# A change to a kernel

A Trainium2 kernel in Tile. Each change is traced through the code before it is run; then its result is given, and at the end why.

## The inputs

From the reference program:

~~~python
kernel_name = 'mk_decoder_preln_d2_seqx_r4_4db693'
~~~

The reference program's inputs, by name, type and shape:

~~~text
x: float32 [8, 256, 256]
ctx_2048: float32 [8, 256, 512]
itok_Bx1_68_817: int32 [8, 1]
L0_attn_Wq: float32 [256, 256]
L0_attn_bq: float32 [256]
L0_attn_Wk: float32 [256, 256]
L0_attn_bk: float32 [256]
L0_attn_Wv: float32 [256, 256]
L0_attn_bv: float32 [256]
L0_attn_Wo: float32 [256, 256]
L0_attn_bo: float32 [256]
L0_xattn_b: float32 [256]
L0_ffn_gate_w: float32 [256, 8]
L0_ffn_experts: float32 [8, 256, 256]
L1_attn_Wq: float32 [256, 256]
L1_attn_Wk: float32 [256, 256]
L1_attn_Wv: float32 [256, 256]
L1_attn_Wo: float32 [256, 256]
L1_xattn_Wq: float32 [256, 1024]
L1_xattn_Wkv: float32 [512, 2048]
L1_xattn_null_kv: float32 [2, 64]
L1_xattn_Wout: float32 [1024, 256]
L1_xattn_ln_scale: float32 [256]
L1_xattn_ln_bias: float32 [256]
L1_ffn_router_DE: float32 [256, 8]
L1_ffn_w1_eDF: float32 [8, 256, 704]
L1_ffn_w3_eDF: float32 [8, 256, 704]
L1_ffn_w2_eFD: float32 [8, 704, 256]
L1_ffn_ws1_DF: float32 [256, 704]
L1_ffn_ws3_DF: float32 [256, 704]
L1_ffn_ws2_FD: float32 [704, 256]
~~~

## The kernel

This version passes the check below. Parts that the changes do not touch are left out, as marked.

~~~python
import math
from contextlib import ExitStack
from functools import partial
import numpy as np
import concourse.bass as bass
import concourse.tile as tile
from concourse import mybir
from concourse._compat import with_exitstack
from concourse.masks import make_identity
F32 = mybir.dt.float32
BF16 = mybir.dt.bfloat16
I32 = mybir.dt.int32
# ... lines 13 to 15 left out
AX = mybir.AxisListType
PSUM = bass.MemoryType.PSUM
DRAM = bass.MemoryType.DRAM
P = 128
B, S, D = 8, 256, 256
NT = B * S // P
H, HD = 16, 16
HP = 32
CTX = 512
XH, XD = 16, 64
E = 8
# ... lines 27 to 30 left out
SLOTS = NT + E - 1
FIRST = 2 * FF
TILES = NT + E // 2
# ... lines 34 to 40 stand in the diff
    keep = ctx.enter_context(tc.tile_pool(name="keep", bufs=1))
    dram = ctx.enter_context(tc.tile_pool(name="dram", bufs=1, space=DRAM))
    odd_i, filled_i, rare_i = (keep.tile([P, 1], I32, name=n) for n in ("odd_i", "filled_i", "rare_i"))
# ... lines 44 to 58 left out
def beyond(ctx: ExitStack, tc: tile.TileContext, out: bass.AP, pos_i, exp_i, xs, packs, yo, stored):
    nc = tc.nc
    one = ctx.enter_context(tc.tile_pool(name="o1", bufs=1))
    work = ctx.enter_context(tc.tile_pool(name="o2", bufs=2))
    mm = ctx.enter_context(tc.tile_pool(name="omm", bufs=2, space=PSUM))
# ... lines 64 to 69 left out
        ps = mm.tile([P, 2, P], F32, tag="tr", name="tr")
# ... lines 71 to 110 left out
    for j in range(NT):
        was, more = (work.tile([P, D], F32, tag=n, name=n, bufs=4) for n in ("was", "more"))
        get = nc.sync.dma_start(was, ov[j])
        for put in stored:
            tc.add_manual_dep(get.ins, put.ins.name, landed, reason="written above")
# ... lines 116 to 126 left out
):
    nc = tc.nc
    const = ctx.enter_context(tc.tile_pool(name="const", bufs=1))
    small = ctx.enter_context(tc.tile_pool(name="small", bufs=4))
# ... lines 131 to 148 left out
    bs = wa.tile([P, 3, D], F32, name="bias")
# ... lines 150 to 172 left out
    nc.vector.tensor_reduce(
        mask2, ident.rearrange("p (g m d) -> p m g d", g=4, m=2), AX.XY, ALU.add
    )
    dens = const.tile([P, 3, NT, H], F32, name="dens")
# ... lines 177 to 187 left out
    def norm_stats(views, eps, pool, tag):
        n = len(views)
        st = pool.tile([P, 2, 6], F32, tag=f"{tag}st", name=f"{tag}st")
        mv = pool.tile([P, 2, 2], F32, tag=f"{tag}mv", name=f"{tag}mv")
        for i, v in enumerate(views):
            nc.vector.bn_stats(st[:, i, :], v)
            nc.vector.bn_aggr(mv[:, i, :], st[:, i, :])
        ve = pool.tile([P, 2], F32, tag=f"{tag}ve", name=f"{tag}ve")
        nc.vector.tensor_scalar(ve[:, :n], mv[:, :n, 1], eps, None, ALU.add)
        rs = pool.tile([P, 2], F32, tag=f"{tag}rs", name=f"{tag}rs")
        nc.gpsimd.tensor_tensor(rs[:, :n], ve[:, :n], mhalf[:, :n], ALU.pow)
        return mv, rs
    def normed(dst, src, mv, rs, i):
        return nc.vector.tensor_scalar(dst, src, mv[:, i, 0:1], rs[:, i : i + 1], ALU.subtract, ALU.mult)
    def layernorm_T(b, work, mm, bufs=2):
        xn = work.tile([P, 2, D], F32, tag="xn", name="xn", bufs=bufs)
        mv, rs = norm_stats([x[:, 2 * b + t, :] for t in range(2)], 1e-5, small, "ln")
        for t in range(2):
            last = normed(xn[:, t, :], x[:, 2 * b + t, :], mv, rs, t)
        return last, transposed(xn, work, mm, "xnT", bufs=bufs)
# ... lines 208 to 212 left out
    def transposed(rows, work, mm, tag, dst=None, bufs=2):
        ps = mm.tile([P, 2, 2 * P], F32, tag="mm", name="tr")
        for t in range(2):
            for c in range(2):
                nc.tensor.transpose(ps[:, c, t * P : (t + 1) * P], rows[:, t, c * P : (c + 1) * P], ident)
        if dst is None:
            dst = work.tile([P, 2, 2 * P], F32, tag=tag, name=tag, bufs=bufs)
        nc.scalar.copy(dst, ps)
        return dst
# ... lines 222 to 224 left out
        engine.memset(t[:, :, :, HD : HD + 1], 1.0)
        return t
    def put_values(engine_copy, v_pad, t, v):
# ... lines 228 to 235 stand in the diff
            self.kT, self.qm, self.v_pad, self.scale, self.causal, self.bias = kT, qm, v_pad, scale, causal, bias
            self.dens, self.exps = dens, {}
            self.attT = work.tile([P, 2, S], F32, tag="attT", name="attT")
# ... lines 239 to 241 left out
        def scores(self, step):
            c, kt, q0 = self.queries(step)
            n = S - q0
            st = scp.tile([P, 4, 2, S], F32, tag="sc", name="st")
            for r in range(4):
                rows = slice(HP * r, HP * r + HP)
# ... lines 248 to 254 stand in the diff
            pTs = []
            for k in range(2):
                pT = work.tile([P, 2, 2, S], F32, tag="pT", name="pT", bufs=4)
                kb = {} if self.bias is None else {"bias": self.bias[:, kt : kt + 1]}
                nc.scalar.activation(
                    pT[:, :, :, :n], st[:, 2 * k : 2 * k + 2, :, :n], AF.Exp, scale=self.scale, **kb
                )
                if self.causal:
                    nc.gpsimd.affine_select(
                        out=pT[:, :, :, :P],
                        in_=pT[:, :, :, :P],
                        compare_op=ALU.is_ge,
                        fill=0.0,
                        base=0,
                        pattern=[[0, 2], [0, 2], [1, P]],
                        channel_multiplier=-1,
                    )
                pTs.append(pT)
            self.exps[step] = pTs
        def values(self, step):
            c, kt, q0 = self.queries(step)
            if kt == 0:
                self.o, self.begun = op.tile([P, 2, S], F32, tag="o", name="o"), {}
            o, pTs = self.o, self.exps.pop(step)
            for m in range(2):
                for j in range(4):
                    made = nc.tensor.matmul(
                        o[HP * j : HP * j + HP, m, q0:],
                        self.v_pad[:, kt, 8 * c + 2 * j + m, :],
                        pTs[j // 2][:, j % 2, m, : S - q0],
# ... lines 285 to 288 left out
                    if kt == 0 and m == 0:
                        self.begun[j] = made
                    else:
                        tc.add_manual_dep(
# ... lines 293 to 300 stand in the diff
        by_q = work.tile([P, 2, n, HP], F32, tag="by_q", name="by_q")
        nc.vector.transpose(by_q.rearrange("p m n w -> p (m n w)"), o.rearrange("p m q -> p (m q)"))
        r = r.rearrange("p (m n) -> p m n", m=2)
        nc.vector.reciprocal(r, by_q[:, :, :, HD])
        both = work.tile([P, n, 2, HD], F32, tag="both", name="att")
        nc.vector.tensor_tensor(
            both.rearrange("p n m d -> p m n d"),
            by_q[:, :, :, :HD],
            r.unsqueeze(3).to_broadcast([P, 2, n, HD]),
            ALU.mult,
        )
        nc.vector.transpose(dst, both.rearrange("p n m d -> p (n m d)"))
    def rotary(qk, t, layer, work):
        qc = work.tile([P, 2 * H, HD], F32, tag="qc", name="qc")
        nc.vector.tensor_tensor(
            qc,
            qk.rearrange("p (h d) -> p h d", d=HD),
            cos[:, t, :].unsqueeze(1).to_broadcast([P, 2 * H, HD]),
            ALU.mult,
        )
        qs = work.tile([P, 2 * H, HD], F32, tag="qs", name="qs")
        if layer == 0:
            of = "p (h i s) -> p s h i"
            src, dst = qk.rearrange(of, s=2, i=HD // 2), qs.rearrange("p h (i s) -> p s h i", s=2)
            sn = sin0[:, t, :].rearrange("p (i s) -> p s i", s=2)
        else:
            of = "p (h s i) -> p s h i"
            src, dst = qk.rearrange(of, s=2, i=HD // 2), qs.rearrange("p h (s i) -> p s h i", s=2)
            sn = sin1[:, t, :].rearrange("p (s i) -> p s i", s=2)
        for s in range(2):
            nc.vector.tensor_tensor(
                dst[:, s],
                src[:, 1 - s],
                sn[:, s, :].unsqueeze(1).to_broadcast([P, 2 * H, HD // 2]),
                ALU.mult,
            )
        return qc.rearrange("p h d -> p (h d)"), qs.rearrange("p h d -> p (h d)")
    class SelfAttention:
        def __init__(self, b, layer, w, wo, bias, v_pad):
            self.b, self.layer, self.w, self.wo, self.bias, self.v_pad = b, layer, w, wo, bias, v_pad
        def load(self):
            if self.layer == 0 and self.b > 1:
# ... lines 343 to 354 stand in the diff
        def projected(self, ps, t, lo, hi):
            for c in range(2):
                product(ps, self.xnT[:, c, bass.ts(t, P)], self.w[:, c, lo:hi], c == 0, c == 1)
        def heads(self, t):
            qk = mm.tile([P, 2 * D], F32, tag="mm", name="qk")
            self.projected(qk, t, 0, 2 * D)
# ... lines 361 to 367 stand in the diff
            put_values(nc.scalar.copy, self.v_pad, t, v[:, :D])
        def begin(self):
            kT = transposed(self.qkr[:, :, D:], work, mm, "kT")
            qps = mm.tile([P, 2, S], F32, tag="mm", name="qps")
            for t in range(2):
                for c in range(2):
                    nc.tensor.transpose(qps[:, c, bass.ts(t, P)], self.qkr[:, t, bass.ts(c, P)], ident)
# ... lines 375 to 385 stand in the diff
            nc.vector.tensor_tensor(xt, xt, ps, ALU.add)
    kbias = const.tile([P, B, 2], F32, name="kbias")
    mask2a = const.tile([P, B, 2], F32, name="mask2a")
    tokid = const.tile([P, 2], F32, name="tokid")
    def key_tables():
        tok_i = const.tile([P, 2], I32, name="tok_i")
        nc.gpsimd.iota(tok_i, [[P, 2]], base=0, channel_multiplier=1)
        nc.vector.tensor_copy(tokid, tok_i)
        seq = const.tile([P, B], F32, name="seq")
        nc.vector.tensor_copy(seq, seq_i)
        alive = const.tile([P, B], F32, name="alive")
        nc.vector.tensor_scalar(alive, seq, 1.0, None, ALU.is_ge)
        for t in range(2):
            hid = small.tile([P, B], F32, tag="hid", name="hid")
            nc.vector.tensor_scalar(hid, seq, tokid[:, t : t + 1], -1.0e12, ALU.is_le, ALU.mult)
            nc.vector.scalar_tensor_tensor(kbias[:, :, t], hid, keyb[:, t : t + 1], alive, ALU.add, ALU.mult)
        nc.vector.tensor_tensor(
            mask2a,
            mask2.unsqueeze(1).to_broadcast([P, B, 2]),
            alive.unsqueeze(2).to_broadcast([P, B, 2]),
            ALU.mult,
        )
    class CrossAttention:
        def __init__(self, b, v_pad):
            self.b, self.v_pad = b, v_pad
        def load(self):
            self.kT = work.tile([P, 2, S], F32, tag="memk", name="memk")
            nc.sync.dma_start(self.kT, a["ctx_T"][self.b, :D].rearrange("(c p) t -> p c t", p=P))
            self.mem = work.tile([P, 2, D], F32, tag="memv", name="memv")
            nc.sync.dma_start(self.mem, a["ctx_2048"][self.b, :, D:].rearrange("(t p) f -> p t f", p=P))
# ... lines 416 to 427 stand in the diff
            for t in range(2):
                for c in range(2):
                    nc.tensor.transpose(qps[:, c, bass.ts(t, P)], self.xn[:, t, bass.ts(c, P)], ident)
            qm = masked_queries(work, qps, mask2a[:, b, :])
            mine = dens[:, 1, 2 * b : 2 * b + 2]
            self.core = Core(self.kT, qm, self.v_pad, HD**-0.5, False, kbias[:, b, :], mine)
        def out(self):
            b = self.b
            ps = mm.tile([P, 2, D], F32, tag="mm", name="oR")
            for t in range(2):
                for c in range(2):
                    nc.tensor.transpose(ps[:, t, bass.ts(c, P)], self.core.attT[:, c, bass.ts(t, P)], ident)
            xb = x[:, 2 * b : 2 * b + 2, :]
            nc.vector.tensor_tensor(xb, xb, ps, ALU.add)
    first = ExitStack()
    pads = first.enter_context(tc.tile_pool(name="pads", bufs=1))
    padv = [padded_values(pads, f"padv{i}", engine) for i, engine in enumerate((nc.vector, nc.gpsimd))]
    work = first.enter_context(tc.tile_pool(name="aw", bufs=2))
    banks = ExitStack()
    mm = banks.enter_context(tc.tile_pool(name="amm", bufs=3, space=PSUM))
# ... lines 448 to 450 left out
    offset = pads.tile([P, D], F32, name="offset")
    def turn():
        for t in range(2):
            qc, qs = rotary(bs[:, :2, :].rearrange("p i d -> p (i d)"), t, 0, work)
            nc.vector.tensor_tensor(turned[:, t, :], qc, qs, ALU.add)
    def add_up():
        ps = mm.tile([P, 2 * D], F32, tag="mm", name="ps")[:, :D]
        bvw = work.tile([P, 2, P], F32, tag="qc", name="bvw")
        nc.vector.tensor_copy(bvw, bv.unsqueeze(2).to_broadcast([P, 2, P]))
        for c in range(2):
            nc.tensor.matmul(ps, bvw[:, c, :], wo0[:, c, :], start=c == 0, stop=c == 1)
        nc.vector.tensor_tensor(offset, bs[:, 2, :], ps, ALU.add)
    w_exp = ExitStack()
    one = w_exp.enter_context(tc.tile_pool(name="b1", bufs=1, side="right"))
    bwork = w_exp.enter_context(tc.tile_pool(name="b2", bufs=2, side="right"))
# ... lines 466 to 469 left out
    def expert_tables():
# ... lines 471 to 474 left out
        nc.gpsimd.dma_start(xs.rearrange("(s p) d -> p s d", p=P), zero.unsqueeze(1).to_broadcast([P, TILES, D]))
        nc.gpsimd.dma_start(
            ye[COMMON * P :].rearrange("(s p) d -> p s d", p=P), zero.unsqueeze(1).to_broadcast([P, TILES - COMMON, D])
        )
        nc.gpsimd.dma_start(yo.rearrange("(s p) d -> p s d", p=P), zero.unsqueeze(1).to_broadcast([P, TILES - COMMON + 1, D]))
        for e in range(E):
            nc.gpsimd.dma_start(packs[e, FF % P :, 2 * FIRST + FF // P * D :], zero[FF % P :])
    def slot_tables():
        key_i = one.tile([P, E, TOP], I32, name="key_i")
        nc.gpsimd.iota(key_i, [[1, E], [E, TOP]], base=0, channel_multiplier=0)
        key = one.tile([P, S], F32, name="key")
        nc.vector.tensor_copy(key, key_i.rearrange("p e r -> p (e r)"))
        kps = mm.tile([P, 2, 2 * P], F32, tag="mm", name="kps")
        keycol = one.tile([P, 2], F32, name="keycol")
        for h in range(2):
            nc.tensor.transpose(kps[:, h, :P], key[:, bass.ts(h, P)], ident)
        nc.vector.tensor_copy(keycol, kps[:, :, 0])
        for h in range(2):
            nc.vector.tensor_scalar(later[:, h, :], key, keycol[:, h : h + 1], None, ALU.is_gt)
        num_i = one.tile([P, S], I32, name="num_i")
        nc.gpsimd.iota(num_i, [[1, S]], base=0, channel_multiplier=0)
        nc.vector.tensor_copy(num, num_i)
# ... lines 497 to 535 stand in the diff
            nc.tensor.transpose(vps[:, bass.ts(t, P)], gt[:, t].rearrange("p b e -> p (b e)"), ident)
        v = bwork.tile([nb * E, S], F32, tag="v", name="v")
        nc.scalar.copy(v, vps)
        top = bwork.tile([nb * E, 2, TOP], F32, tag="top", name="top")
        place = bwork.tile([nb * E, TOP], U32, tag="place", name="place")
        for r in range(0, TOP, 8):
            nc.vector.max(top[:, 1, r : r + 8], v)
# ... lines 543 to 548 stand in the diff
        idx_row = bwork.tile([P, nb, S], F32, tag="idx_row", name="idx_row")
        nc.sync.dma_start(
            idx_row.rearrange("p b s -> p (b s)"), slots[0:1, :].to_broadcast([P, nb * S])
        )
        by_half = bwork.tile([2 * nb, 2, P], F32, tag="by_half", name="by_half")
        nc.sync.dma_start(by_half, slots.rearrange("k (q s) -> q k s", s=P))
        yield
        cps = mm.tile([P, 2, 2 * nb], F32, tag="mm", name="cps")
        for k in range(2):
            nc.tensor.transpose(cps[:, k, :], by_half[:, k, :], ident[: 2 * nb, : 2 * nb])
        col = bwork.tile([P, 2, 2 * nb], F32, tag="col", name="col")
        nc.vector.tensor_copy(col, cps)
        over = bwork.tile([P, 2 * nb], F32, tag="over", name="over")
        weight = bwork.tile([P, 2 * nb], F32, tag="weight", name="weight")
        apart = mybir.DependencyInfo(mybir.DependencyClass.Sync, mybir.DependencyReason.DATA)
        picks = []
        def picked(b):
            pick = bwork.tile([P, 2, S], F32, tag="pick", name="pick")
            for t in range(2):
                nc.gpsimd.tensor_scalar(pick[:, t, :], idx_row[:, b, :], tokid[:, t : t + 1], None, ALU.is_equal)
            picks.append(pick)
        picked(0)
        yield
        for b in range(nb):
            pick, put = picks[b], bwork.tile([P, 2, S], F32, tag="put", name="put")
            rps = mm.tile([P, 2, S], F32, tag="mm", name="rps")
            for c in range(2):
                for t in range(2):
                    product(rps[:, c, :], xn[:, 2 * b + t, bass.ts(c, P)], pick[:, t, :], t == 0, t == 1)
            rT = bwork.tile([P, 2, S], F32, tag="rT", name="rT")
            rows_made = nc.scalar.copy(rT, rps)
            yield
            y = mm.tile([P, 2, D], F32, tag="mm", name="y")
# ... lines 582 to 591 left out
            for h in range(2):
                q = 2 * b + h
                junk = bwork.tile([P, S], F32, tag="junk", name="junk")
                for made in (
# ... lines 596 to 605 left out
                ):
                    tc.add_manual_dep(made.ins, rows_made.ins.name, apart, reason="one entry's at a time")
# ... lines 608 to 610 left out
            ys = bwork.tile([P, 2, D], F32, tag="ys", name="ys")
# ... lines 612 to 617 left out
            back = mm.tile([P, 2, D], F32, tag="mm", name="back")
# ... lines 619 to 624 left out
    units = []
    for b in range(0, B, 2):
        for i in range(2):
            units.append(SelfAttention(b + i, 0, wqkv0, wo0, (turned, offset), padv[i]))
        for i in range(2):
            units.append(CrossAttention(b + i, padv[i]))
    wqkv1, wo1 = weights("l1_wqkv", 3 * D, None), weights("l1_wo", D, None)
    sin1 = const.tile([P, 2, HD], F32, name="sin1")
    for b in range(B):
        units.append(SelfAttention(b, 1, wqkv1, wo1, None, padv[b % 2]))
    nc8 = XH // 2
    def weights_x():
        w_exp.close()
        wd = ctx.enter_context(tc.tile_pool(name="wd", bufs=1, side="right"))
        wproj = ExitStack()
# ... lines 640 to 658 left out
    def tables_x(wd, wq_x, wout_x, nkrow, nvcol):
        wn = wd.tile([P, 2, 2, XD], F32, name="wn")
        nc.gpsimd.memset(wn, 0.0)
        for k in range(2):
            byk = work.tile([P, XH, XD], F32, tag="pT", name="byk", bufs=4)
            nc.vector.tensor_tensor(
                byk,
                wq_x[:, k, :].rearrange("p (h d) -> p h d", d=XD),
                nkrow.unsqueeze(1).to_broadcast([P, XH, XD]),
                ALU.mult,
            )
            for i in range(2):
                nc.vector.tensor_reduce(
                    wn[:, k, :, HP * i : HP * i + nc8 // 2],
                    byk.rearrange("p (c i g) d -> p i g c d", i=2, g=2)[:, i],
                    AX.X,
# ... lines 675 to 677 left out
        nc.vector.tensor_reduce(own, ident.rearrange("p (g w) -> p g w", g=2), AX.X, ALU.add)
# ... lines 679 to 681 left out
        for c in range(nc8):
            at = HP * (c % 2) + c // 2
            nc.vector.tensor_copy(nvs[:, c, at : at + XD + 1 : XD], own)
        nvw = wd.tile([P, D], F32, name="nvw")
        ps = mm.tile([P, 2, S], F32, tag="mm", name="nvw")
        for c in range(nc8):
            nc.tensor.matmul(ps[:, 0, :], nvs[:, c, :], wout_x[:, c, :], start=c == 0, stop=c == nc8 - 1)
        nc.vector.tensor_copy(nvw, ps[:, 0, :])
        hot = wd.tile([P, nc8, HP], F32, name="hot8")
        nc.gpsimd.memset(hot, 0.0)
# ... lines 692 to 759 stand in the diff
        if n == 2:
            nc.sync.dma_start(wqkv1, a["l1_wqkv"].rearrange("(c p) f -> p c f", p=P))
            nc.sync.dma_start(wo1, a["l1_wo"].rearrange("(c p) f -> p c f", p=P))
            nc.sync.dma_start(sin1, a["sin_halves"].rearrange("(t p) d -> p t d", p=P))
        if n + 2 < len(units):
            units[n + 2].load()
        for k in range(4):
            if k < 3:
# ... lines 768 to 777 stand in the diff
        opening.close()
    wn, nvw, hot8 = tables_x(wd, wq_x, wout_x, nkrow, nvcol)
    order.close()
    for t in range(2):
        units[-1].out(t)
    first.close()
    banks.close()
    banks = ExitStack()
    mm = banks.enter_context(tc.tile_pool(name="xmm", bufs=3, space=PSUM))
# ... lines 787 to 804 left out
    w_s = ExitStack()
# ... lines 806 to 809 left out
    def load_router():
        router = pool_s.tile([P, 2, E], F32, name="router")
        nc.gpsimd.dma_start(router, a["L1_ffn_router_DE"].rearrange("(c p) e -> p c e", p=P))
        shared.update(router=router, xnT=pool_s.tile([P, 2, B * S], F32, name="xnTe"))
# ... lines 814 to 817 left out
    def hidden(mid, first, n, pair, silu):
        for i in range(NFC):
# ... lines 820 to 827 left out
            yield nc.vector.tensor_tensor(mid[:fw, i, :n], sl, h3, ALU.mult)
    def hidden_shared(q, pair, silu):
        def first(h, lo):
            for c in range(2):
                nc.tensor.matmul(
                    h, shared["ws13"][:, c, lo : lo + P], shared["xnT"][:, c, bass.ts(q, 2 * S)], start=c == 0, stop=c == 1
# ... lines 834 to 838 left out
        for dst, p, q in ((t1, b12, b11), (t2, b22, t1), (t3, b22, b12), (t4, b21, t2)):
            nc.vector.tensor_tensor(dst, p, q, ALU.subtract)
        return b11, b21, b22, t4, t1, t2, t3
    def hidden_seven(q, of_w, sx, mm, pair, spare):
        mid, xnT, lo = shared["mid_s"][q % 2], shared["xnT"], 2 * S * q
# ... lines 844 to 851 left out
        def chunks(first, n):
# ... lines 853 to 858 left out
            def product_of(which, bank, fresh):
                for k in range(n):
                    made = nc.tensor.matmul(
# ... lines 862 to 874 left out
            zb = mm.tile([P, 2 * S], F32, tag="mm", name="hz")[:, : n * S]
# ... lines 876 to 915 left out
        ht = mm.tile([P, 2 * S], F32, tag="mm", name="ht")
# ... lines 917 to 925 left out
    def routed_norm(b, work):
        xn = work.tile([P, 2, D], F32, tag="y", name="xne", bufs=1)
        mv, rs = norm_stats([x[:, 2 * b + t, :] for t in range(2)], 1e-5, small, "ln")
# ... lines 929 to 936 left out
        ps = mm.tile([P, 2, D], F32, tag="mm", name="sc")
# ... lines 938 to 964 left out
        nc.gpsimd.memset(tile_of("at", E + 1, 2)[:, 0, :], 0.0)
# ... lines 966 to 982 left out
    def counted():
        hotf = route["hot"].rearrange("p j e -> p (j e)")
        counts = op.tile([P, 2 * NT * E + 1], F32, tag="o", name="counts")
# ... lines 986 to 989 left out
        nc.vector.tensor_copy(route["run"][:, NT // 2 :, :].rearrange("p j e -> p (j e)"), counts[:, :n])
        nc.vector.tensor_copy(route["before"].rearrange("p j e -> p (j e)"), counts[:, n : 2 * n])
        nc.vector.tensor_scalar(route["odd"], counts[:, 2 * n :], P - 0.5, None, ALU.is_lt)
    def null_cross_attention(phase):
        work = phase.enter_context(tc.tile_pool(name="d2", bufs=2))
        wsum = wproj.enter_context(tc.tile_pool(name="wsum", bufs=1, side="right"))
        scale = XD**-0.5
# ... lines 997 to 999 left out
                ps = mm.tile([P, 2, S], F32, tag="mm", name="fm")
# ... lines 1001 to 1082 left out
            zb = mm.tile([P, 2 * S], F32, tag="mm", name=f"{name}z")
# ... lines 1084 to 1100 left out
        def vals(v, ctxT):
            for t in range(2):
                for hh in range(0, XH, 8):
                    ps = mm.tile([P, 8, XD], F32, tag="mm", name="vps")
                    lo = (XH + hh) * XD
                    for cc in range(CTX // P):
                        product(
                            ps.rearrange("p h d -> p (h d)"),
                            ctxT[:, cc, bass.ts(t, P)],
                            wkv_x[:, cc, lo : lo + 8 * XD],
                            cc == 0,
                            cc == CTX // P - 1,
                        )
                    nc.scalar.copy(v[:, t, hh : hh + 8, :], ps)
        def null_key(xnT):
            nps = mm.tile([P, 2, S], F32, tag="mm", name="nps")
# ... lines 1117 to 1121 left out
        def weighted(kT, v, qT):
# ... lines 1123 to 1137 left out
            def sums(c, both):
                for g in range(2):
                    at = XD * g + HP * (c % 2)
# ... lines 1141 to 1157 left out
                o = mm.tile([P, 2, S], F32, tag="mm", name="ox")
# ... lines 1159 to 1175 left out
        def reciprocals(b, den, en):
# ... lines 1177 to 1180 left out
            rs = work.tile([P, nc8, S], F32, tag="rs", name="rs", bufs=1)
            for g in range(2):
                for i in range(2):
                    at = XD * g + HP * i
# ... lines 1185 to 1212 left out
        def outward(b, oT, en):
            y = work.tile([P, 2, D], F32, tag="y", name="yx", bufs=1)
            ps = mm.tile([P, 2, D], F32, tag="mm", name="wo")
# ... lines 1216 to 1221 left out
            mv, rs = norm_stats([y[:, t, :] for t in range(2)], 1e-6, small, "lx")
            for t in range(2):
                xt = x[:, 2 * b + t, :]
# ... lines 1225 to 1236 left out
        _, xnT = layernorm_T(0, work, mm, 1)
# ... lines 1238 to 1247 left out
        order = ExitStack()
        for b in range(B):
# ... lines 1250 to 1253 left out
            if more:
                _, xnT = layernorm_T(b + 1, work, mm, 1)
# ... lines 1256 to 1258 left out
            else:
# ... lines 1260 to 1264 left out
                sums = phase.enter_context(tc.tile_pool(name="sums", bufs=1, side="right"))
# ... lines 1266 to 1306 left out
        with tc.manual_schedule(engines={mybir.EngineType.PE, mybir.EngineType.DVE}):
            for i, _ in enumerate(quarter(1)):
                if i == 0:
                    xn = routed_norm(B - 1, work)
# ... lines 1311 to 1319 left out
    def token_experts(phase):
        one = phase.enter_context(tc.tile_pool(name="e1", bufs=1))
        work = phase.enter_context(tc.tile_pool(name="e2", bufs=2))
        wts = phase.enter_context(tc.tile_pool(name="e3", bufs=4))
        mm = phase.enter_context(tc.tile_pool(name="emm", bufs=4, space=PSUM))
# ... lines 1325 to 1332 left out
            ps = mm.tile([P, 2 * D], F32, tag="mm", name="out")[:, :D]
# ... lines 1334 to 1340 left out
        def joined(q, mid, i):
            xt = x[:, 4 * q + i, :]
            nc.vector.tensor_tensor(xt, xt, outward(mid, ws2, i * P), ALU.add)
# ... lines 1344 to 1349 left out
        order = ExitStack()
        order.enter_context(tc.manual_schedule(engines={mybir.EngineType.PE, mybir.EngineType.DVE}))
# ... lines 1352 to 1355 left out
        run, spare, half = route["run"], route["sums"], NT // 2
        for d in (1, 2, 4, 8):
# ... lines 1358 to 1360 left out
            run, spare = spare, run
# ... lines 1362 to 1370 left out
        tiles = one.tile([P, 2 * E], F32, name="tiles")
# ... lines 1372 to 1374 left out
        at = route["at"]
# ... lines 1376 to 1380 left out
        begin = one.tile([P, 2, E], F32, name="begin")
# ... lines 1382 to 1392 left out
        nc.vector.tensor_tensor(place, rank_in, route["before"], ALU.add)
# ... lines 1394 to 1446 left out
        def rows(t):
            xr = work.tile([P, D], F32, tag="xr", name="xr", bufs=4)
            get = nc.gpsimd.dma_start(xr, xs[bass.ts(t, P), :])
            for put in puts:
                tc.add_manual_dep(get.ins, put.ins.name, landed, reason="a tile's rows come from any token")
            return xr
# ... lines 1453 to 1467 left out
            ps = mm.tile([P, 2, 2 * P], F32, tag="mm", name="xrp")
# ... lines 1469 to 1486 left out
            ps = mm.tile([P, 2 * D], F32, tag="mm", name="out")[:, :D]
# ... lines 1488 to 1521 left out
        with tc.manual_schedule(engines={mybir.EngineType.PE, mybir.EngineType.SP}):
# ... lines 1523 to 1526 left out
        with tc.manual_schedule(engines={mybir.EngineType.PE}):
# ... lines 1528 to 1537 left out
        with tc.issue_after(last.ins), tc.manual_schedule(engines={mybir.EngineType.DVE}):
# ... lines 1539 to 1553 left out
def general(ctx: ExitStack, tc: tile.TileContext, a: dict, out: bass.AP):
    nc = tc.nc
    const = ctx.enter_context(tc.tile_pool(name="const", bufs=1))
    small = ctx.enter_context(tc.tile_pool(name="small", bufs=4))
# ... lines 1558 to 1626 left out
    def norm_stats(views, eps, pool, tag):
        n = len(views)
        st = pool.tile([P, 2, 6], F32, tag=f"{tag}st", name=f"{tag}st")
        mv = pool.tile([P, 2, 2], F32, tag=f"{tag}mv", name=f"{tag}mv")
        for i, v in enumerate(views):
            nc.vector.bn_stats(st[:, i, :], v)
            nc.vector.bn_aggr(mv[:, i, :], st[:, i, :])
        ve = pool.tile([P, 2], F32, tag=f"{tag}ve", name=f"{tag}ve")
        nc.vector.tensor_scalar(ve[:, :n], mv[:, :n, 1], eps, None, ALU.add)
        rs = pool.tile([P, 2], F32, tag=f"{tag}rs", name=f"{tag}rs")
        nc.gpsimd.tensor_tensor(rs[:, :n], ve[:, :n], mhalf[:, :n], ALU.pow)
        return mv, rs
    def normed(dst, src, mv, rs, i):
        nc.vector.tensor_scalar(dst, src, mv[:, i, 0:1], rs[:, i : i + 1], ALU.subtract, ALU.mult)
    def layernorm_T(b, work, mm):
        xn = work.tile([P, 2, D], F32, tag="xn", name="xn")
        mv, rs = norm_stats([x[:, 2 * b + t, :] for t in range(2)], 1e-5, small, "ln")
# ... lines 1644 to 1646 left out
    def transposed(rows, work, mm, tag, dst=None):
        ps = mm.tile([P, 2, 2 * P], F32, tag="mm", name="tr")
        for t in range(2):
            for c in range(2):
                nc.tensor.transpose(ps[:, c, t * P : (t + 1) * P], rows[:, t, c * P : (c + 1) * P], ident)
        if dst is None:
            dst = work.tile([P, 2, 2 * P], F32, tag=tag, name=tag)
        nc.scalar.copy(dst, ps)
        return dst
# ... lines 1656 to 1664 left out
        ps = ps_pool.tile([P, 4, P], F32, tag="mm", name="hT")
# ... lines 1666 to 1669 left out
    def attention(pad, shift, v_aug, scale, causal, pools):
        work, mm, smp, stp, op = pools
# ... lines 1672 to 1702 left out
        q0 = P if causal else 0
        n = 2 * S - q0
        def scores(h):
            c, rows = h // 4, slice(HP * (h % 4), HP * (h % 4) + shift + 1)
            st = stp.tile([P, 2 * S], F32, tag="st", name="st")
            pT = work.tile([P, 2 * S], F32, tag="pT", name="pT", bufs=4)
            nc.tensor.matmul(st[:, :S], kT[rows, c, :P], qT[rows, c, :], start=True, stop=not causal)
            if causal:
                nc.tensor.matmul(st[:, :P], identb, mask_kq, start=False, stop=True)
            nc.tensor.matmul(st[:, S:n], kT[rows, c, P:], qT[rows, c, q0:], start=True, stop=not causal)
            if causal:
                nc.tensor.matmul(st[:, S:n], identb, mask_kq, start=False, stop=True)
            nc.scalar.activation(pT[:, :n], st[:, :n], AF.Exp, scale=scale)
            return pT
        def values(h, pT):
            for t in range(2):
                tiles = range(t + 1) if causal else range(2)
                for kt in tiles:
                    at = kt * S + t * P - (q0 if kt else 0)
# ... lines 1722 to 1739 left out
    def self_attention(b, layer, w, wo, bias, pad, pools):
        work, mm = pools[:2]
        _, xnT = layernorm_T(b, work, mm)
        v_aug = work.tile([P, 2, H, HD + 1], F32, tag="v_aug", name="v_aug")
        nc.gpsimd.memset(v_aug[:, :, :, HD : HD + 1], 1.0)
        for t in range(2):
# ... lines 1746 to 1753 left out
            qk = mm.tile([P, 2 * D], F32, tag="mm", name="qk")
            projected(qk, 0, 2 * D)
            v = mm.tile([P, 2 * D], F32, tag="mm", name="v")
            projected(v[:, :D], 2 * D, 3 * D)
            nc.scalar.copy(v_aug[:, t, :, :HD], v[:, :D].rearrange("p (h d) -> p h d", d=HD))
            qc = work.tile([P, 2 * H, HD], F32, tag="qc", name="qc")
# ... lines 1760 to 1765 left out
            qs = work.tile([P, 2 * H, HD], F32, tag="qs", name="qs")
# ... lines 1767 to 1786 left out
        attT = transposed(att, work, mm, "attT")
        for t in range(2):
            ps = mm.tile([P, 2 * D], F32, tag="mm", name="ao")[:, :D]
# ... lines 1790 to 1808 left out
    def cross_attention(b, pad, pools):
        work, mm = pools[:2]
# ... lines 1811 to 1814 left out
        mv, rs = norm_stats([x[:, 2 * b + t, :] for t in range(2)], 1e-5, small, "ln")
        for t in range(2):
            heads = mem[:, t, :].rearrange("p (s h d) -> p s h d", s=2, d=HD)
# ... lines 1818 to 1834 left out
    with ExitStack() as phase:
        pads = phase.enter_context(tc.tile_pool(name="pads0", bufs=1))
# ... lines 1837 to 1850 left out
    def chosen_experts(phase):
        one = phase.enter_context(tc.tile_pool(name="b1", bufs=1))
        work = phase.enter_context(tc.tile_pool(name="b2", bufs=2))
        mm = phase.enter_context(tc.tile_pool(name="bmm", bufs=2, space=PSUM))
        acc = phase.enter_context(tc.tile_pool(name="bacc", bufs=2, space=PSUM))
        yps = phase.enter_context(tc.tile_pool(name="by", bufs=2, space=PSUM))
        sums = phase.enter_context(tc.tile_pool(name="bs", bufs=2, space=PSUM))
        xn = one.tile([P, NT, D], F32, name="xnb")
        lg = sums.tile([P, NT, E], F32, tag="sum", name="lg")
        for b in range(B):
            mv, rs = norm_stats([x[:, 2 * b + t, :] for t in range(2)], 1e-5, small, "ln")
            for t in range(2):
                normed(xn[:, 2 * b + t, :], x[:, 2 * b + t, :], mv, rs, t)
            xnT = transposed(xn[:, 2 * b : 2 * b + 2, :], work, mm, "xnT")
# ... lines 1865 to 1871 left out
        gt = one.tile([P, 2, B, E], F32, name="gt")
        for it in range(8):
            cs = sums.tile([P, B, E], F32, tag="sum", name="cs")
            for t in range(2):
                nc.tensor.matmul(cs, ones, g[:, :, t, :], start=t == 0, stop=t == 1)
            rc = work.tile([P, B, E], F32, tag="rc", name="rc")
            nc.vector.reciprocal(rc, cs)
            nc.vector.tensor_tensor(g, g, rc.unsqueeze(2).to_broadcast([P, B, 2, E]), ALU.mult)
            rsum = work.tile([P, B, 2], F32, tag="rsum", name="rsum")
            nc.vector.tensor_reduce(rsum, g, AX.X, ALU.add)
            rr = work.tile([P, B, 2], F32, tag="rr", name="rr")
# ... lines 1883 to 1898 left out
        slots = dram.tile([2, B * S], F32, name="slots")
# ... lines 1900 to 1913 left out
        key = one.tile([P, S], F32, name="key")
        nc.vector.tensor_copy(key, key_i.rearrange("p e r -> p (e r)"))
        kps = mm.tile([P, 2, 2 * P], F32, tag="mm", name="kps")
# ... lines 1917 to 1949 left out
            rps = mm.tile([P, 2, S], F32, tag="mm", name="rps")
# ... lines 1951 to 1979 left out
    with ExitStack() as phase:
        pads = phase.enter_context(tc.tile_pool(name="pads1", bufs=1))
# ... lines 1982 to 1988 left out
        work = phase.enter_context(tc.tile_pool(name="d2", bufs=2))
        mm = phase.enter_context(tc.tile_pool(name="dmm", bufs=2, space=PSUM))
        smp = phase.enter_context(tc.tile_pool(name="dsm", bufs=2, space=PSUM))
        stp = phase.enter_context(tc.tile_pool(name="dst", bufs=2, space=PSUM))
# ... lines 1993 to 2044 left out
                    ps = mm.tile([P, 2, S], F32, tag="mm", name="fm")
# ... lines 2046 to 2061 left out
                    ps = mm.tile([P, 8, XD], F32, tag="mm", name="vps")
# ... lines 2063 to 2077 left out
                ns = mm.tile([P, 2 * S], F32, tag="mm", name="ns")[:, :XH]
# ... lines 2079 to 2092 left out
            tps = mm.tile([P, 4 * S], BF16, tag="mm", name="tps")
# ... lines 2094 to 2098 left out
            nps = mm.tile([P, 2 * S], F32, tag="mm", name="nps")[:, :S]
# ... lines 2100 to 2143 left out
                on = work.tile([P, 2, P], F32, tag="on", name="on")
                for t in range(2):
                    divided(on[:, t, :], o[:, t], 2, XD)
                ops = mm.tile([P, 2 * S], F32, tag="mm", name="ops")[:, :S]
# ... lines 2148 to 2152 left out
                ps = mm.tile([P, 2 * D], F32, tag="mm", name="wo")[:, :D]
# ... lines 2154 to 2166 left out
    def token_experts(phase):
        one = phase.enter_context(tc.tile_pool(name="e1", bufs=1))
        work = phase.enter_context(tc.tile_pool(name="e2", bufs=2))
        wts = phase.enter_context(tc.tile_pool(name="e3", bufs=2))
        mm = phase.enter_context(tc.tile_pool(name="emm", bufs=2, space=PSUM))
        hp = phase.enter_context(tc.tile_pool(name="eh", bufs=2, space=PSUM))
        sums = phase.enter_context(tc.tile_pool(name="es", bufs=1, space=PSUM))
# ... lines 2174 to 2188 left out
        xn = one.tile([P, NT, D], F32, name="xne")
        xnT = one.tile([P, 2, B * S], F32, name="xnTe")
# ... lines 2191 to 2225 left out
        counts = sums.tile([P, 2, NT, E], F32, tag="count", name="counts")
        count, before = counts[:, 0], counts[:, 1]
# ... lines 2228 to 2360 left out
~~~

## The check

Each version is built for the chip and then run in the instruction-level simulator with its race detector on. The run must end, and the outputs must be finite and agree with the reference within bounds. A version can fail by a data race, a semaphore race, a deadlock, NaN or inf, wrong values, a read of memory that it has not written, or a refusal by the build. The simulator fills memory that was never written with NaN and refuses most reads of bytes that still belong to an earlier tile. Tile gives a tile its slot at its first write; tiles of one tag take their slots in the order in which the code first writes them, while other ready work may be reordered; a deadlock over slots is found when the kernel is built. The race detector takes semaphore waits and drains, with what follows from them, as order. Queue order serves between TensorE's matmuls and transposes, except in the row-tile case below; on another engine it does not order a compute instruction's write after an earlier compute instruction's read, whatever the distance. It also counts as data races, when nothing orders them, two engines on one PSUM bank and 32-partition quadrant, reads included; two matmuls from different row tiles of one tiling mode into one bank and quadrant; and two Pool instructions in which different Q7 cores both read or both write the same 16 partitions, the cores being counted from each operand's start partition. A wait on an engine's compute instruction covers its earlier compute instructions. Most reads of SBUF or PSUM bytes last written under another tensor's name are refused, padding included.

## Change 1, to the kernel above

~~~diff
--- before.py
+++ after.py
@@ -34,7 +34,7 @@
 COMMON = NT + 1
 PAIRED = NT - E // 2
 NEG = -1.0e30
-SOON = 60
+PINNED = {mybir.EngineType.PE, mybir.EngineType.DVE, mybir.EngineType.Activation}
 @with_exitstack
 def decoder(ctx: ExitStack, tc: tile.TileContext, a: dict, out: bass.AP):
     nc = tc.nc
@@ -228,8 +228,8 @@
         engine_copy(v_pad[:, t, :, :HD], v.rearrange("p (h d) -> p h d", d=HD))
     def masked_queries(work, ps, masks):
         qm = work.tile([P, 2, 2, S], F32, tag="qm", name="qm")
-        nc.vector.tensor_scalar(qm[:, :, 0, :], ps, masks[:, 0:1], None, ALU.mult)
-        nc.scalar.activation(qm[:, :, 1, :], ps, AF.Copy, scale=masks[:, 1:2])
+        nc.vector.tensor_scalar(qm[:, 0], ps, masks[:, 0:1], None, ALU.mult)
+        nc.scalar.activation(qm[:, 1], ps, AF.Copy, scale=masks[:, 1:2])
         return qm
     class Core:
         def __init__(self, kT, qm, v_pad, scale, causal, bias, dens):
@@ -248,7 +248,7 @@
                 nc.tensor.matmul(
                     st[:, r, :, :n],
                     self.kT[rows, c, bass.ts(kt, P)],
-                    self.qm[rows, c, :, q0:],
+                    self.qm[rows, :, c, q0:],
                     start=True,
                     stop=True,
                 )
@@ -293,8 +293,7 @@
                             made.ins, self.begun[j].ins.name, after, reason="it clears the bank's marks"
                         )
             if kt:
-                with tc.high_priority(offset=SOON):
-                    divided_T(self.attT[:, c, :], o, self.dens[:, c, :])
+                divided_T(self.attT[:, c, :], o, self.dens[:, c, :])
     after = mybir.DependencyInfo(mybir.DependencyClass.NoSync, mybir.DependencyReason.DATA)
     def divided_T(dst, o, r):
         n = S // HP
@@ -343,12 +342,12 @@
                 load_x(self.b)
             if self.layer == 1:
                 pack(self.b)
+        def stats(self):
+            self.mv, self.rs = norm_stats([x[:, 2 * self.b + t, :] for t in range(2)], 1e-5, small, "ln")
         def norm(self):
-            with tc.high_priority(offset=SOON):
-                self.xn = work.tile([P, 2, D], F32, tag="xn", name="xn")
-                mv, rs = norm_stats([x[:, 2 * self.b + t, :] for t in range(2)], 1e-5, small, "ln")
-                for t in range(2):
-                    self.head = normed(self.xn[:, t, :], x[:, 2 * self.b + t, :], mv, rs, t)
+            self.xn = work.tile([P, 2, D], F32, tag="xn", name="xn")
+            for t in range(2):
+                self.head = normed(self.xn[:, t, :], x[:, 2 * self.b + t, :], self.mv, self.rs, t)
         def rows(self):
             self.xnT = transposed(self.xn, work, mm, "xnT")
             self.qkr = work.tile([P, 2, 2 * D], F32, tag="qkr", name="qkr")
@@ -361,7 +360,11 @@
             qc, qs = rotary(qk, t, self.layer, work)
             if self.bias is not None:
                 nc.gpsimd.tensor_tensor(qc, qc, self.bias[0][:, t, :], ALU.add)
-            (nc.vector if t else nc.gpsimd).tensor_tensor(self.qkr[:, t, :], qc, qs, ALU.add)
+            if not t:
+                nc.gpsimd.tensor_tensor(self.qkr[:, t, :], qc, qs, ALU.add)
+            self.parts = qc, qs
+        def joined(self):
+            nc.vector.tensor_tensor(self.qkr[:, 1, :], *self.parts, ALU.add)
         def vals(self, t):
             v = mm.tile([P, 2 * D], F32, tag="mm", name="v")
             self.projected(v[:, :D], t, 2 * D, 3 * D)
@@ -375,11 +378,14 @@
             qm = masked_queries(work, qps, mask2)
             mine = dens[:, 2 * self.layer, 2 * self.b : 2 * self.b + 2]
             self.core = Core(kT, qm, self.v_pad, 1.0 / math.sqrt(HD), self.layer == 1, None, mine)
+        def biased(self):
+            if self.bias is not None:
+                for t in range(2):
+                    xt = x[:, 2 * self.b + t, :]
+                    nc.gpsimd.tensor_tensor(xt, xt, self.bias[1], ALU.add)
         def out(self, t):
             b, attT = self.b, self.core.attT
             xt = x[:, 2 * b + t, :]
-            if self.bias is not None:
-                nc.gpsimd.tensor_tensor(xt, xt, self.bias[1], ALU.add)
             ps = mm.tile([P, 2 * D], F32, tag="mm", name="ao")[:, :D]
             for c in range(2):
                 product(ps, attT[:, c, bass.ts(t, P)], self.wo[:, c, :], c == 0, c == 1)
@@ -416,12 +422,12 @@
         def vals(self):
             for t in range(2):
                 put_values(nc.gpsimd.tensor_copy, self.v_pad, t, self.mem[:, t, :])
+        def stats(self):
+            self.mv, self.rs = norm_stats([x[:, 2 * self.b + t, :] for t in range(2)], 1e-5, small, "ln")
         def norm(self):
-            with tc.high_priority(offset=SOON):
-                self.xn = work.tile([P, 2, D], F32, tag="xn", name="xnx")
-                mv, rs = norm_stats([x[:, 2 * self.b + t, :] for t in range(2)], 1e-5, small, "ln")
-                for t in range(2):
-                    normed(self.xn[:, t, :], x[:, 2 * self.b + t, :], mv, rs, t)
+            self.xn = work.tile([P, 2, D], F32, tag="xn", name="xnx")
+            for t in range(2):
+                normed(self.xn[:, t, :], x[:, 2 * self.b + t, :], self.mv, self.rs, t)
         def begin(self):
             b = self.b
             qps = mm.tile([P, 2, S], F32, tag="mm", name="qpsx")
@@ -497,39 +503,35 @@
     def chosen_experts(b0, nb):
         xn = bwork.tile([P, 2 * nb, D], F32, tag="xnb", name="xnb")
         g = bwork.tile([P, nb, 2, E], F32, tag="g", name="g")
-        def normed_rows(b):
-            with tc.high_priority(offset=SOON):
-                mv, rs = norm_stats([x[:, 2 * (b0 + b) + t, :] for t in range(2)], 1e-5, small, "ln")
-                for t in range(2):
-                    normed(xn[:, 2 * b + t, :], x[:, 2 * (b0 + b) + t, :], mv, rs, t)
-        normed_rows(0)
-        yield
         for b in range(nb):
-            xnT = transposed(xn[:, 2 * b : 2 * b + 2, :], work, mm, "xnT")
+            mv, rs = norm_stats([x[:, 2 * (b0 + b) + t, :] for t in range(2)], 1e-5, small, "ln")
+            yield
+            for t in range(2):
+                normed(xn[:, 2 * b + t, :], x[:, 2 * (b0 + b) + t, :], mv, rs, t)
+            yield
+        for b in range(nb):
+            xnT = transposed(xn[:, 2 * b : 2 * b + 2, :], bwork, mm, "xnbT")
             yield
             lg = mm.tile([P, 2, D], F32, tag="mm", name="lg")
             for t in range(2):
                 for c in range(2):
                     product(lg[:, t, :E], xnT[:, c, bass.ts(t, P)], gate[:, c, :], c == 0, c == 1)
             nc.vector.tensor_scalar(g[:, b], lg[:, :, :E], 1e-6, None, ALU.max)
-            if b + 1 < nb:
-                normed_rows(b + 1)
             yield
         gt = bwork.tile([P, 2, nb, E], F32, tag="gt", name="gt")
         for it in range(8):
             cs = mm.tile([P, nb, E], F32, tag="mm", name="cs")
             for t in range(2):
                 product(cs, ones, g[:, :, t, :], t == 0, t == 1)
-            with tc.high_priority(offset=SOON):
-                rc = bwork.tile([P, nb, E], F32, tag="rc", name="rc")
-                nc.vector.reciprocal(rc, cs)
-                nc.vector.tensor_tensor(g, g, rc.unsqueeze(2).to_broadcast([P, nb, 2, E]), ALU.mult)
-                rsum = bwork.tile([P, nb, 2], F32, tag="rsum", name="rsum")
-                nc.vector.tensor_reduce(rsum, g, AX.X, ALU.add)
-                rr = bwork.tile([P, nb, 2], F32, tag="rr", name="rr")
-                nc.vector.reciprocal(rr, rsum)
-                dst = gt.rearrange("p t b e -> p b t e") if it == 7 else g
-                nc.vector.tensor_tensor(dst, g, rr.unsqueeze(3).to_broadcast([P, nb, 2, E]), ALU.mult)
+            rc = bwork.tile([P, nb, E], F32, tag="rc", name="rc")
+            nc.vector.reciprocal(rc, cs)
+            nc.vector.tensor_tensor(g, g, rc.unsqueeze(2).to_broadcast([P, nb, 2, E]), ALU.mult)
+            rsum = bwork.tile([P, nb, 2], F32, tag="rsum", name="rsum")
+            nc.vector.tensor_reduce(rsum, g, AX.X, ALU.add)
+            rr = bwork.tile([P, nb, 2], F32, tag="rr", name="rr")
+            nc.vector.reciprocal(rr, rsum)
+            dst = gt.rearrange("p t b e -> p b t e") if it == 7 else g
+            nc.vector.tensor_tensor(dst, g, rr.unsqueeze(3).to_broadcast([P, nb, 2, E]), ALU.mult)
             yield
         vps = mm.tile([nb * E, S], F32, tag="mm", name="vps")
         for t in range(2):
@@ -543,6 +545,7 @@
             nc.vector.max_index(place[:, r : r + 8], top[:, 1, r : r + 8], v)
             if r + 8 < TOP:
                 nc.vector.match_replace(v, top[:, 1, r : r + 8], v, NEG)
+                yield
         nc.vector.tensor_copy(top[:, 0, :], place)
         slots = dram.tile([2, nb * S], F32, name=f"slots{b0}")
         nc.sync.dma_start(slots.rearrange("k (q r) -> q k r", r=TOP), top)
@@ -692,68 +695,75 @@
         for i in range(2):
             nc.gpsimd.memset(hot.rearrange("p c w -> p (c w)")[:, HP * i : nc8 * HP : 2 * HP + 1], 1.0)
         return wn, nvw, hot
-    sides = {(n, k): [] for n in range(len(units)) for k in range(4)}
-    def beside(n, k, *made):
-        if n >= 0:
-            sides[n, k] += made
-    ex = [chosen_experts(2 * i, 2) for i in range(B // 2)]
-    def experts_at(i, n, *counts):
-        for k, m in enumerate(counts):
-            beside(n, k, *[lambda: next(ex[i], None)] * m)
+    plan = {}
+    def beside(n, k, at, *made):
+        plan.setdefault((n, k), []).append((at, made))
+    def run(n, k, early):
+        for at, made in sorted(plan.get((n, k), ()), key=lambda p: p[0]):
+            if (at == EARLY) == early:
+                for one_made in made:
+                    one_made()
+    EARLY = 0
     for n, u in enumerate(units):
         if u.__class__ is SelfAttention:
-            beside(n - 2, 2, u.norm)
-            beside(n - 1, 0, partial(u.heads, 0), partial(u.heads, 1))
-            beside(n - 1, 1, partial(u.vals, 0), partial(u.vals, 1))
-            beside(n - 1, 2, u.begin)
-            beside(n - 2, 3, u.rows)
-            if u.layer:
-                beside(n + 1, 2, partial(u.out, 0)) if n + 1 < len(units) else None
-                beside(n + 1, 3, partial(u.out, 1)) if n + 1 < len(units) else None
-            else:
-                beside(n + 1, 0, partial(u.out, 0), partial(u.out, 1))
-    for n, u in enumerate(units):
-        if u.__class__ is CrossAttention:
-            beside(n - 1, 0, u.norm)
-            beside(n - 1, 1, u.vals)
-            beside(n - 1, 2, u.begin)
-            beside(n + 1, 0 if n == 15 else 2, u.out)
-    beside(0, 1, add_up)
-    beside(3, 3, slot_tables)
-    for i in range(3):
-        n = 4 * i + 5
-        experts_at(i, n, 2, 2, 1, 1)
-        experts_at(i, n + 1, *((1, 2, 2, 2) if i == 2 else (1, 1, 1, 1)))
-        experts_at(i, n + 2, *((0, 1, 0, 0) if i == 2 else (0, 1, 1, 1)))
-        if i < 2:
-            experts_at(i, n + 3, 1, 0, 0, 1)
-            experts_at(i, n + 4, 0, 1, 1, 1)
-            experts_at(i, n + 5, 0, 1, 1, 1)
+            beside(n - 2, 1, 80, u.stats)
+            beside(n - 2, 2, EARLY, u.norm)
+            beside(n - 2, 2, 30, u.rows)
+            beside(n - 2, 3, 30, partial(u.heads, 0))
+            beside(n - 1, 0, 30, partial(u.heads, 1))
+            beside(n - 1, 1, 20, u.joined)
+            beside(n - 1, 1, 30, partial(u.vals, 0))
+            beside(n - 1, 1, 60, u.begin)
+            beside(*((n, 0, 40) if u.layer else (n - 1, 2, 30) if n % 4 else (n - 1, 3, 40)), partial(u.vals, 1))
+            beside(n, 3, 80, u.biased)
+            for t in range(2):
+                beside(n + 1, *((2 + t, 40) if u.layer else (0, 20 + t)), partial(u.out, t))
         else:
-            experts_at(i, n + 3, 1, 1, 1, 1)
-            experts_at(i, n + 4, 0, 1, 1, 1)
-    experts_at(3, 16, 1, 1, 1, 1)
-    experts_at(3, 17, 1, 2, 2, 2)
-    experts_at(3, 18, 1, 1, 1, 0)
-    experts_at(3, 19, 0, 1, 1, 2)
-    experts_at(3, 20, 1, 2, 0, 0)
-    units[0].norm()
-    opening = ExitStack()
-    opening.enter_context(tc.issue_after(units[0].head.ins))
-    turn()
-    order = ExitStack()
-    order.enter_context(tc.manual_schedule(engines={mybir.EngineType.PE}))
-    units[0].rows()
-    for t in range(2):
-        units[0].heads(t)
-        units[0].vals(t)
-    units[1].norm()
+            beside(n - 1, 0, 80, u.stats, u.vals)
+            beside(n - 1, 1, EARLY, u.norm)
+            beside(n - 1, 1, 60, u.begin)
+            beside(n + 1, *((2, 40) if n % 4 == 2 else (0, 20)), u.out)
+    beside(0, 2, 40, add_up)
+    beside(3, 3, 50, slot_tables)
+    begun = (-1, 3, 80), (0, 0, EARLY), (0, 0, 80), (0, 1, EARLY)
+    pieces = begun + (
+        (0, 3, 40), (1, 0, 70), (1, 2, 40), (1, 3, 40),
+        (2, 0, 70), (2, 1, 45), (2, 2, 10), (2, 2, 70), (2, 3, 70), (3, 0, 70), (3, 1, 45), (3, 2, 70),
+        (3, 3, 10), (4, 0, EARLY), (4, 0, 85), (4, 1, EARLY),
+        (4, 2, 70), (4, 3, 10), (5, 1, 10), (5, 2, 15), (5, 3, 10), (6, 1, 10), (6, 2, 15),
+    )
+    sooner = pieces[:-6] + ((4, 3, 35), (5, 0, 50), (5, 1, 35), (5, 2, 50), (5, 3, 50), (6, 0, 50))
+    soonest = begun + (
+        (0, 1, 65), (0, 2, 35), (0, 2, 50), (0, 3, 50),
+        (1, 0, 45), (1, 1, 10), (1, 1, 70), (1, 2, 70), (1, 3, 35), (1, 3, 70), (2, 0, 35), (2, 0, 70),
+        (2, 1, 10), (2, 2, EARLY), (2, 2, 85), (2, 3, EARLY),
+        (3, 0, 70), (3, 1, 10), (3, 2, 35), (3, 3, 35), (3, 3, 50), (4, 0, 50), (4, 1, 10),
+    )
+    ex = [chosen_experts(2 * i, 2) for i in range(B // 2)]
+    for i, made in enumerate(ex):
+        for n, k, at in (pieces, pieces, sooner, soonest)[i]:
+            beside(4 * i + 4 + n, k, at, partial(next, made, None))
     for u in units[:2]:
-        u.load()
-    key_tables()
-    units[0].begin()
-    units[1].rows()
-    units[0].core.scores(0)
+        u.stats()
+        u.norm()
+        if u is units[0]:
+            opening = ExitStack()
+            opening.enter_context(tc.issue_after(u.head.ins))
+            turn()
+            order = ExitStack()
+            order.enter_context(tc.manual_schedule(engines=PINNED))
+        u.rows()
+        u.heads(0)
+        if u is units[0]:
+            u.vals(0)
+            u.heads(1)
+            u.joined()
+            u.vals(1)
+            for v in units[:2]:
+                v.load()
+            key_tables()
+            u.begin()
+            u.core.scores(0)
     for n, u in enumerate(units):
         if n == 1:
             expert_tables()
@@ -768,10 +778,10 @@
                 u.core.scores(k + 1)
             elif n + 1 < len(units):
                 units[n + 1].core.scores(0)
+            run(n, k, True)
             u.core.values(k)
-            for made in sides[n, k]:
-                made()
-            if (n, k) == (20, 3):
+            run(n, k, False)
+            if (n, k) == (20, 1):
                 for left in ex:
                     assert next(left, None) is None
                 wd, ctxs, wproj, wkv_x, wq_x, wout_x, nkrow, nvcol, lns, lnb = weights_x()
~~~

### Trace

1. Hunks in order.
 - `SOON` goes and `PINNED` (PE, DVE, Activation) arrives.
 - `masked_queries` and `Core.scores` turn `qm` from [P, c, m, S] to [P, m, c, S].
 - `divided_T` loses its priority block.
 - Both attentions split `norm` into `stats` and `norm`.
 - `heads` keeps `self.parts`, and `joined` does the t=1 addition on DVE.
 - `biased` takes the Pool addition of `bias[1]` out of `out`.
 - `chosen_experts` splits stats and normed by yields, moves its transposed tile to `bwork` tag `xnbT`, and yields inside the top loop.
 - The side table becomes `plan`/`beside`/`run`, with an early run before `values(k)`. The prelude is rewritten, and `weights_x` is called at (20, 1) instead of (20, 3).

2. `qm` layout. Writes are `qm[:, 0]` and `qm[:, 1]`, each [P, 2, S], from `ps` [P, 2, S]. The read is `self.qm[rows, :, c, q0:]`, that is [32, 2, S-q0], into `st[:, r, :, :n]` with n = S-q0. Index m is still the second axis of `st`, and 2·256 = 512 columns is one bank. The bytes are both written before `Core` is used. DVE and ACT both read one PSUM bank in `masked_queries`, and Tile serializes a same-bank pair within a tensor. Closed by the matching subscript.

3. Prelude against the table. For n=0 every key with n-1 or n-2 is negative and never run. The prelude does stats, norm, rows, heads(0), vals(0), heads(1), joined, vals(1), begin and scores(0), so all are present. For n=1 the keys (-1, ·) drop stats, norm, rows and heads(0), which the second prelude pass does. Then (0,0,30) heads(1), (0,1,20) joined, (0,1,30) vals(0), (0,1,60) begin, (0,2,30) vals(1). `units[1].core.scores(0)` is traced at n=0, k=3, after begin. Nothing is missing or done twice.

4. Is `self.parts` overwritten before `joined`? For unit n, heads(1) runs at (n-1,0,30) and joined at (n-1,1,20). The next `qc` user is heads(0) of unit n+1 at (n-1,3,30). `add_up` takes tag `qc` at (0,2,40), after unit 1's joined at (0,1,20). heads(0) also sets `parts`, but heads(1) replaces it first. Two slots hold. Then begin at (n-1,1,60) reads `qkr` with both halves written.

5. Values pads. `vals(1)` of layer 1 sits at (n,0,40), after `values(0)` is traced. Does `values(0)` need it? It reads `self.v_pad[:, kt, ...]` with kt=0. `o` is opened at kt=0 and divided at kt≠0, so kt alternates and step 1 is the first to read kt=1, traced after the late run of k=0. Reuse: unit 4 (pad 0) writes at (3,1,30), and unit 2 was the last reader. Unit 2 writes pad 0 at (1,0,80), after unit 0. Unit 16 (pad 0) writes at (15,1,30), after unit 14. No write precedes its older readers in the code.

6. `x` order. Self layer 0, n=4: biased (4,3,80), out (5,0,20) and (5,0,21); cross unit 6 has stats at (5,0,80). n=5: out at (6,0,20), and unit 7 stats at (6,0,80). `offset` comes from `add_up` at (0,2,40), and unit 0's biased is at (0,3,80). So the offset is written before it is read. Cross n=2 out is at (3,2,40), n=3 out at (4,0,20).

7. Experts against `x`. For i=0, piece 1 (3,3,80) takes stats of batch 0, after (3,2,40). Piece 3 (4,0,80) takes stats of batch 1, after (4,0,20). `slot_tables` is at (3,3,50), before the generator begins. Same offsets hold for i=3: units 14 and 15 finish at (15,2,40) and (16,0,20), pieces at (15,3,80) and (16,0,80).

8. Do the piece counts reach the end of each generator? `pieces` has 4+4+8+4+7 = 27. `sooner` is 21+6 = 27. `soonest` is 4+4+8+4+7 = 27. The old counts total 21 for each i: 6+4+3+2+3+3, 6+7+1+4+3, and 4+7+3+4+3. New yields: four instead of one for the norms, and three in the top loop, because E·TOP = S makes TOP 32, with r = 0, 8, 16 satisfying `r + 8 < TOP`. That is +6, and 21+6 = 27. Yields in the unseen lines are unchanged, so coverage is the same. The assert also passes on a yielded None, so the count, not the assert, is what protects here.

9. Do experts finish before layer 1 reads `x`? ex0 ends at (10,2), unit 16 stats at (14,1,80). ex1 ends at (14,2), unit 18 stats at (16,1,80). ex2 ends at (18,0,50), unit 20 stats at (18,1,80). ex3 ends at (20,1,10), unit 22 stats at (20,1,80). The last is tight, but `sorted` by `at` puts 10 before 80.

10. Slots under pinned order. The question is whether any tag has more live tiles than slots in code order.
 - `sc`: scores(k+1) follows the exp of k, traced earlier.
 - `pT`: two per step, two steps live, bufs=4.
 - `xnT`: unit n's last read is (n,0,40), and unit n+2 writes at (n,2,30).
 - `qm`, `kT`: unit n+2's begin is at (n+1,1,60), after unit n.
 - `attT`: out of n at the latest (n+1,3,40), while n+2 first writes in its own k=1.
 - `xnb`: ex2 writes at (12,0), ex0 ended at (10,2).
 - `v`, `top`: held over three yields, by one generator at a time, since ex3 reaches them at (18,1) and ex2 at (15,3).
 - `lnmv`, `lnrs`: four slots, each released within about one step.
 
 All pinned engines follow one code order, and every tile's last reader precedes its slot's next writer, so no cycle appears. `y` may live across a yield in left-out lines. Three `mm` slots leave two for the short-lived tiles.

11. Pool is not pinned. Its `pow` sits between DVE `ve` and `normed`, both traced in order, so pinned DVE merely stalls. Tile generates the semaphores for these accesses.

12. Space. `xnbT` adds 2·2·256·4·… = 2 KiB × 2 = 4 KiB on the right side. The total cannot be formed from printed lines. `weights_x` at (20,1) closes `w_exp` first, after ex3's last piece, and the assert precedes it.

13. Names. `SOON`, `sides` and `experts_at` have no remaining use in printed lines. `run` as a function does not clash with the local `run` in `token_experts`. `EARLY` is assigned before `run` is called.

14. Weighing. No certain fault was found. Remaining risks are the unformed space total and a slot cycle through unseen generator lines. The riskiest new access is unit 22's stats of `x` at (20,1,80), closed by ex3's last piece `(4, 1, 10)` landing at (20,1,10). The forecast is a pass.

Verdict before the run: it passes the check (chance of passing: 82 in 100).

### Result

The version passed the check.

## Why change 1 passed

A near version deadlocked:

~~~text
DeadlockException: Deadlock detected!
Tile xnT_3596 (needed by I-3597, InstTensorCopy from kernel.py::220) is waiting for a slot of tag 'xnT' (without tag= or offset=, a tile's tag is its name) of pool 'aw' (bufs=2); all of that tag's slots are held by xnT_3329, xnT_3578.
If the tiles on a line above must be live at the same time, raise bufs= for their tag or give some of them another tag.
  line 2365, in kernel: with tile.TileContext(nc) as tc:
~~~

From that version to this one:

~~~diff
--- before.py
+++ after.py
@@ -377,10 +377,11 @@
                     nc.tensor.transpose(qps[:, c, bass.ts(t, P)], self.qkr[:, t, bass.ts(c, P)], ident)
             qm = masked_queries(work, qps, mask2)
+            mine = dens[:, 2 * self.layer, 2 * self.b : 2 * self.b + 2]
+            self.core = Core(kT, qm, self.v_pad, 1.0 / math.sqrt(HD), self.layer == 1, None, mine)
+        def biased(self):
             if self.bias is not None:
                 for t in range(2):
                     xt = x[:, 2 * self.b + t, :]
                     nc.gpsimd.tensor_tensor(xt, xt, self.bias[1], ALU.add)
-            mine = dens[:, 2 * self.layer, 2 * self.b : 2 * self.b + 2]
-            self.core = Core(kT, qm, self.v_pad, 1.0 / math.sqrt(HD), self.layer == 1, None, mine)
         def out(self, t):
             b, attT = self.b, self.core.attT
@@ -510,5 +511,5 @@
             yield
         for b in range(nb):
-            xnT = transposed(xn[:, 2 * b : 2 * b + 2, :], work, mm, "xnT")
+            xnT = transposed(xn[:, 2 * b : 2 * b + 2, :], bwork, mm, "xnbT")
             yield
             lg = mm.tile([P, 2, D], F32, tag="mm", name="lg")
@@ -715,4 +716,5 @@
             beside(n - 1, 1, 60, u.begin)
             beside(*((n, 0, 40) if u.layer else (n - 1, 2, 30) if n % 4 else (n - 1, 3, 40)), partial(u.vals, 1))
+            beside(n, 3, 80, u.biased)
             for t in range(2):
                 beside(n + 1, *((2 + t, 40) if u.layer else (0, 20 + t)), partial(u.out, t))
~~~

The tight place is tag `xnT` of pool `aw`, two slots, now that `PINNED` includes Activation. A layer-1 unit n writes its `xnT` at (n-2,2,30) and last reads it in `vals(1)` at (n,0,40). So at (16,2) units 17 and 18 hold both slots, until (17,0,40) and (18,0,40). Unit 19 writes at (17,2,30), after unit 17's release. Units alone fit.

In the near version `chosen_experts` also drew from that tag: `transposed(xn[:, 2 * b : 2 * b + 2, :], work, mm, "xnT")`. `soonest` puts ex3's two transposes at (16,1,65) and (16,2,50). At the second, both slots belong to units 17 and 18, likely the message's `xnT_3329` and `xnT_3578`, and the expert's copy is likely the waiting `xnT_3596`. That copy stands on pinned Activation ahead of unit 17's exps; pinned PE needs them for `values(0)` before `vals(1)` can free a slot. The cycle closes.

The deciding rule: a tag's tiles take slots in the order in which the code first writes them, and a slot frees only after the last access to its tile, here a read. Here `bwork, mm, "xnbT"` gives the experts their own two slots. The other difference, the Pool addition moved from `begin` to `biased`, touches no `xnT` tile.

On a chip. No chip run of this version is shown, and a pass in the simulator leaves that open.

The trace in hindsight. The forecast was right. Step 10 decided it: "unit n's last read is (n,0,40), and unit n+2 writes at (n,2,30)" is exact for layer 1 and suffices because experts no longer use `xnT`. It did not count `xnbT` or name the experts' former share.

Step 8's 27 against 21+6 recounts correctly. Step 5's alternation of `kt` rests on the left-out `queries`; step 10's remarks on `y` and `mm` rest on left-out generator lines. The pass settles the space total of step 12 and the slot doubts of step 14 for this build.

To carry over. When a change pins another engine to code order, count each tag's live tiles over every user of that tag, side generators included, at the step where most are held.
